# Expert-weight prefetch on the SP queue re-timed against the GpSimd scatter-adds in the mixture-of-experts phase

A Trainium2 kernel in raw Bass, reviewed for correctness before it was run.

## The reference

~~~python
import numpy as np
import jax
import jax.numpy as jnp
def _softmax(x, axis=-1):
    return jax.nn.softmax(x, axis=axis)
def _gelu(x):
    return jax.nn.gelu(x, approximate=True)
def _silu(x):
    return jax.nn.silu(x)
def _sigmoid(x):
    return jax.nn.sigmoid(x)
def _layernorm(x, axis=-1, eps=1e-05):
    m = jnp.mean(x, axis=axis, keepdims=True)
    v = jnp.var(x, axis=axis, keepdims=True)
    return (x - m) / jnp.sqrt(v + eps)
def _scatter_add(tgt, idx, src, axis=0):
    return tgt.at[idx].add(src)
def _segment_sum(src, seg, n):
    return jax.ops.segment_sum(src, seg, n)
kernel_name = 'mk_macaron_d1_jaxref_r8_9a9d88'
def setup_inputs(seed: int=0):
    np.random.seed(seed)
    _w = jnp.asarray
    def _L0_attn_setup():
        import jax, jax.numpy as jnp
        import numpy as np
        B, T, C = (2, 256, 256)
        NH, NKV, HD = (16, 8, 32)
        SOFTCAP = 50.0
        ROPE_BASE = 10000.0
        def _rotate_half(x):
            x1, x2 = (x[..., :x.shape[-1] // 2], x[..., x.shape[-1] // 2:])
            return jnp.concatenate((-x2, x1), axis=-1)
        def _rope_cos_sin(t, head_dim, dtype):
            inv_freq = 1.0 / ROPE_BASE ** (jnp.arange(0, head_dim, 2, dtype=jnp.int32).astype(jnp.float32) / head_dim)
            pos = jnp.arange(t, dtype=jnp.float32)
            freqs = pos[:, None] * inv_freq[None, :]
            emb = jnp.concatenate((freqs, freqs), axis=-1)
            return (jnp.cos(emb).astype(dtype)[None, None], jnp.sin(emb).astype(dtype)[None, None])
        key = jax.random.key(seed)
        ks = jax.random.split(key, 5)
        s = 0.02
        return {'X': jax.random.normal(ks[0], (B, T, C), dtype=jnp.float32), 'Wq': jax.random.normal(ks[1], (C, NH * HD), dtype=jnp.float32) * s, 'Wk': jax.random.normal(ks[2], (C, NKV * HD), dtype=jnp.float32) * s, 'Wv': jax.random.normal(ks[3], (C, NKV * HD), dtype=jnp.float32) * s, 'Wo': jax.random.normal(ks[4], (NH * HD, C), dtype=jnp.float32) * s}
    _L0_attn_in = _L0_attn_setup()
    def _L0_ffn_setup():
        import jax, jax.numpy as jnp
        import numpy as np
        B, S, H = (2, 256, 256)
        E, K, F = (32, 4, 176)
        FS = 704
        EPS = 1e-06
        CAP = 128
        key = jax.random.key(seed)
        ks = jax.random.split(key, 10)
        s = 0.02
        return {'hidden_states': jax.random.normal(ks[0], (B, S, H), jnp.float32), 'w_norm': 1.0 + 0.02 * jax.random.normal(ks[1], (H,), jnp.float32), 'w_router': s * jax.random.normal(ks[2], (H, E), jnp.float32), 'w_gate': s * jax.random.normal(ks[3], (E, H, F), jnp.float32), 'w_up': s * jax.random.normal(ks[4], (E, H, F), jnp.float32), 'w_down': s * jax.random.normal(ks[5], (E, F, H), jnp.float32), 'sw_gate': s * jax.random.normal(ks[6], (H, FS), jnp.float32), 'sw_up': s * jax.random.normal(ks[7], (H, FS), jnp.float32), 'sw_down': s * jax.random.normal(ks[8], (FS, H), jnp.float32), 'w_shared_gate': s * jax.random.normal(ks[9], (H, 1), jnp.float32)}
    _L0_ffn_in = _L0_ffn_setup()
    _d = {'L0_attn_X': _L0_attn_in['X'], 'L0_attn_Wq': _L0_attn_in['Wq'], 'L0_attn_Wk': _L0_attn_in['Wk'], 'L0_attn_Wv': _L0_attn_in['Wv'], 'L0_attn_Wo': _L0_attn_in['Wo'], 'L0_ffn_w_norm': _L0_ffn_in['w_norm'], 'L0_ffn_w_router': _L0_ffn_in['w_router'], 'L0_ffn_w_gate': _L0_ffn_in['w_gate'], 'L0_ffn_w_up': _L0_ffn_in['w_up'], 'L0_ffn_w_down': _L0_ffn_in['w_down'], 'L0_ffn_sw_gate': _L0_ffn_in['sw_gate'], 'L0_ffn_sw_up': _L0_ffn_in['sw_up'], 'L0_ffn_sw_down': _L0_ffn_in['sw_down'], 'L0_ffn_w_shared_gate': _L0_ffn_in['w_shared_gate']}
    _x0 = _d['L0_attn_X']
    _d['L0_attn_X'] = jax.random.normal(jax.random.fold_in(jax.random.key(seed), 1), (16, 256, 256), dtype=_x0.dtype)
    del _x0
    return _d
def reference(L0_attn_X, L0_attn_Wq, L0_attn_Wk, L0_attn_Wv, L0_attn_Wo, L0_ffn_w_norm, L0_ffn_w_router, L0_ffn_w_gate, L0_ffn_w_up, L0_ffn_w_down, L0_ffn_sw_gate, L0_ffn_sw_up, L0_ffn_sw_down, L0_ffn_w_shared_gate):
    def _L0_attn_ref(X, Wq, Wk, Wv, Wo):
        import jax, jax.numpy as jnp
        import numpy as np
        B, T, C = (2, 256, 256)
        NH, NKV, HD = (16, 8, 32)
        SOFTCAP = 50.0
        ROPE_BASE = 10000.0
        def _rotate_half(x):
            x1, x2 = (x[..., :x.shape[-1] // 2], x[..., x.shape[-1] // 2:])
            return jnp.concatenate((-x2, x1), axis=-1)
        def _rope_cos_sin(t, head_dim, dtype):
            inv_freq = 1.0 / ROPE_BASE ** (jnp.arange(0, head_dim, 2, dtype=jnp.int32).astype(jnp.float32) / head_dim)
            pos = jnp.arange(t, dtype=jnp.float32)
            freqs = pos[:, None] * inv_freq[None, :]
            emb = jnp.concatenate((freqs, freqs), axis=-1)
            return (jnp.cos(emb).astype(dtype)[None, None], jnp.sin(emb).astype(dtype)[None, None])
        b, t, c = X.shape
        n_rep = NH // NKV
        q = (X @ Wq).reshape(b, t, NH, HD).transpose(0, 2, 1, 3)
        k = (X @ Wk).reshape(b, t, NKV, HD).transpose(0, 2, 1, 3)
        v = (X @ Wv).reshape(b, t, NKV, HD).transpose(0, 2, 1, 3)
        cos, sin = _rope_cos_sin(t, HD, X.dtype)
        q = q * cos + _rotate_half(q) * sin
        k = k * cos + _rotate_half(k) * sin
        k = jnp.repeat(k, n_rep, axis=1)
        v = jnp.repeat(v, n_rep, axis=1)
        scale = 256.0 ** (-0.5)
        att = jnp.einsum('bhqd,bhkd->bhqk', q, k) * scale
        att = SOFTCAP * jnp.tanh(att / SOFTCAP)
        causal = jnp.tril(jnp.ones((t, t), dtype=bool))
        att = jnp.where(causal[None, None], att, -jnp.inf)
        att = jax.nn.softmax(att, axis=-1)
        y = jnp.einsum('bhqk,bhkd->bhqd', att, v)
        y = y.transpose(0, 2, 1, 3).reshape(b, t, NH * HD)
        return y @ Wo
    def _L0_ffn_ref(hidden_states, w_norm, w_router, w_gate, w_up, w_down, sw_gate, sw_up, sw_down, w_shared_gate):
        import jax, jax.numpy as jnp
        import numpy as np
        B, S, H = (2, 256, 256)
        E, K, F = (32, 4, 176)
        FS = 704
        EPS = 1e-06
        CAP = 128
        inp = hidden_states
        xf = inp.astype(jnp.float32)
        var = jnp.mean(xf * xf, axis=-1, keepdims=True)
        x = (w_norm * (xf * jax.lax.rsqrt(var + EPS))).astype(inp.dtype)
        Bq, Sq, Hq = x.shape
        x = x.reshape(-1, Hq)
        T = Bq * Sq
        logits = x @ w_router
        probs = jax.nn.softmax(logits.astype(jnp.float32), axis=-1)
        w_topk, sel = jax.lax.top_k(probs, K)
        w_topk = w_topk.astype(x.dtype)
        flat_e = sel.reshape(-1)
        order = jnp.argsort(flat_e)
        sorted_e = flat_e[order]
        counts = jnp.zeros((E,), jnp.int32).at[flat_e].add(1)
        starts = jnp.cumsum(counts) - counts
        pos = jnp.arange(T * K) - starts[sorted_e]
        tok = order // K
        valid = pos < CAP
        dest = jnp.where(valid, pos, CAP)
        buf = jnp.zeros((E, CAP + 1, Hq), x.dtype).at[sorted_e, dest].set(x[tok])
        buf = buf[:, :CAP]
        g = jnp.einsum('ech,ehf->ecf', buf, w_gate)
        u = jnp.einsum('ech,ehf->ecf', buf, w_up)
        y = jnp.einsum('ecf,efh->ech', jax.nn.silu(g) * u, w_down)
        wv = w_topk.reshape(-1)[order] * valid.astype(x.dtype)
        gath = y[sorted_e, jnp.minimum(pos, CAP - 1)]
        out = jnp.zeros((T, Hq), x.dtype).at[tok].add(gath * wv[:, None])
        sh = jax.nn.silu(x @ sw_gate) * (x @ sw_up) @ sw_down
        sh = jax.nn.sigmoid(x @ w_shared_gate) * sh
        out = out + sh
        return inp + out.reshape(Bq, Sq, Hq)
    x = L0_attn_X
    x = x + 0.5 * _L0_ffn_ref(_layernorm(x, axis=-1), L0_ffn_w_norm, L0_ffn_w_router, L0_ffn_w_gate, L0_ffn_w_up, L0_ffn_w_down, L0_ffn_sw_gate, L0_ffn_sw_up, L0_ffn_sw_down, L0_ffn_w_shared_gate)
    x = x + _L0_attn_ref(_layernorm(x, axis=-1), L0_attn_Wq, L0_attn_Wk, L0_attn_Wv, L0_attn_Wo)
    x = x + 0.5 * _L0_ffn_ref(_layernorm(x, axis=-1), L0_ffn_w_norm, L0_ffn_w_router, L0_ffn_w_gate, L0_ffn_w_up, L0_ffn_w_down, L0_ffn_sw_gate, L0_ffn_sw_up, L0_ffn_sw_down, L0_ffn_w_shared_gate)
    return x
_drawn_inputs = setup_inputs
def setup_inputs(seed=0):
    import zlib
    import numpy as np
    out = dict(_drawn_inputs(seed))
    spreads = {}
    factors = {'L0_attn_Wq': 8.0,
     'L0_attn_Wk': 8.0,
     'L0_attn_Wv': 3.769,
     'L0_attn_Wo': 3.772,
     'L0_ffn_w_norm': 8.0,
     'L0_ffn_w_router': 8.0,
     'L0_ffn_w_gate': 8.0,
     'L0_ffn_w_up': 8.0,
     'L0_ffn_w_down': 8.0,
     'L0_ffn_sw_gate': 6.956,
     'L0_ffn_sw_up': 6.87,
     'L0_ffn_sw_down': 6.856,
     'L0_ffn_w_shared_gate': 8.0}
    for name, (base, spread) in spreads.items():
        noise = np.random.default_rng([zlib.crc32(name.encode()), seed]).standard_normal(out[name].shape)
        drawn = base * np.exp(spread * noise) if base else spread * noise
        out[name] = jnp.asarray(drawn.astype(out[name].dtype))
    for name, factor in factors.items():
        out[name] = (out[name] * factor).astype(out[name].dtype)
    return out
~~~

## The kernel before

This version passed the check below.

Parts that the change does not touch are left out, as marked.

~~~python
from contextlib import ExitStack
import numpy as np
import concourse.bass as bass
from concourse import mybir
P = 128
F32 = mybir.dt.float32
F32R = mybir.dt.float32r
BF16 = mybir.dt.bfloat16
I32 = mybir.dt.int32
U32 = mybir.dt.uint32
ALU = mybir.AluOpType
ACT = mybir.ActivationFunctionType
AX = mybir.AxisListType
SEQS, SEQ, C = 16, 256, 256
T = SEQS * SEQ
KC = C // P
HEADS, KV_HEADS, HD = 16, 8, 32
REP = HEADS // KV_HEADS
E, TOPK, FE = 32, 4, 176
FS = 704
CAP = 128
LN_EPS, RMS_EPS = 1e-5, 1e-6
BLK = 512
NB = T // BLK
TJ = BLK // P
MT = 6
LAST = FS - 5 * P
GU = 2 * MT - 1
RW = E + 2
PAD = P
UNDERFLOW = -104.0
SOFTCAP = 50.0
QK_SCALE = 256.0 ** -0.5
FD = FE // 2
HELD_W = 4
HELD_ROWS = 6
HELD_Y = 4
HELD_X = 4
ZW = C + E
HELD_F = 3
STORES = (2,) * (HELD_X - 1) + (TJ, 1)
LAST_ORDER = (2, 3, 0, 1)
TILES = T // P
WARM = 36
# ... lines 45 to 61 left out
class SharedWeights:
# ... lines 63 to 88 left out
    def load_up(self, sp):
        sp.dma_start(self.up[:], self.ins["sw_up"].rearrange("(k p) f -> p k f", p=P)).then_inc(self.up_loaded, 16)
    def load_down(self, sp):
        sp.dma_start(self.down[:, 0:MT - 1, :], self.ins["sw_down"][0:(MT - 1) * P, :].rearrange("(c p) n -> p c n", p=P)
                     ).then_inc(self.down_loaded, 16)
# ... lines 94 to 230 left out
def setup(nc, m, ins, front, weights, scratch, sem):
# ... lines 232 to 244 left out
    def on_sync(sp):
# ... lines 246 to 256 left out
        weights.load_up(sp)
        weights.load_down(sp)
        sp.wait_ge(made, 2)
        for rows in (m.z_rows, m.acc1, m.acc2):
# ... lines 261 to 311 left out
    def rows_cleared(pool):
        pool.wait_ge(cleared, 3 * 16)
    begin = Stage([])
    begin.on_sync, begin.on_gpsimd, begin.on_tensor = on_sync, on_gpsimd, on_tensor
    begin.on_scalar, begin.on_vector = on_scalar, on_vector
    begin.router_split, begin.rows_cleared = router_split, rows_cleared
    return begin
def ffn(nc, m, tag, acc, front, ins, attention_next=False):
    ctx = ExitStack()
    with ctx:
        def sb(name, shape, dt, scope=ctx):
            return scope.enter_context(nc.sbuf_tensor(f"{name}_{tag}", shape, dt))
        def psum(name, shape):
            return ctx.enter_context(nc.psum_tensor(f"{name}_{tag}", shape, F32))
        signals = []
        begun = {}
        def sem(name, total=0):
            if name not in m.shared:
                m.shared[name] = (nc.alloc_semaphore(name=name), total)
                signals.append(m.shared[name][0])
                begun[signals[-1]] = 0
            else:
                begun[m.shared[name][0]] = m.shared[name][1]
            return m.shared[name][0]
        def reached(engine, signal, value):
            engine.wait_ge(signal, begun.get(signal, 0) + value)
        def at_least(engine, signal, value):
            if value > 0:
                reached(engine, signal, value)
        ROUTES = ((0, 1, 2), (2, 3, 4), (4, 5, 6), (6, 7, None))
        MERGED = 4
        LEAD = 16
        EARLY = 3
        HALVES, THIRDS = 2, 3
        PIECES = GU * HALVES + TJ * THIRDS
        LAST_PIECE = (NB - MERGED) * PIECES
        COMBINED = NB - 1
        SPLITS_FROM = LEAD + 5 * E // 2
        COMBINE_AT = [LAST_PIECE - 12, LAST_PIECE - 9, LAST_PIECE - 7]
        x = front.x
        x_hi = sb("x_hi", [P, HELD_X - 1, KC, BLK], F32R)
        x_lo = sb("x_lo", [P, HELD_X - 1, KC, BLK], F32R)
        gathered_rows = sb("rows", [P, HELD_ROWS, ZW], F32)
        slots = sb("slots", [P, E], I32)
        start = sb("start", [P, E8], F32)
        end = sb("end", [P, E8], F32)
        local = sb("local", [P, 2, 4], F32)
        token = sb("token", [P, 2, 4], F32)
        sb("apart", [P, E8 * P], mybir.dt.uint8)
        weights, attention_weights = None, None
        with ExitStack() as until_routed:
            z = sb("z", [P, 2, TJ, C], F32, until_routed)
            x_hi_fourth = sb("x_hi_fourth", [P, KC, BLK], F32R, until_routed)
            x_lo_fourth = sb("x_lo_fourth", [P, KC, BLK], F32R, until_routed)
            base_fourth = sb("base_fourth", [P, TJ, C], F32, until_routed)
            probs = sb("probs", [P, 2, TJ, E], F32, until_routed)
            if attention_next:
                weights = SharedWeights(nc, m, ins, lambda name, shape, dt: sb(name, shape, dt, until_routed), sem)
        in_tile = sb("in_tile", [P, E8, P], BF16)
        to_end = sb("to_end", [P, E8, P], BF16)
        below = sb("below", [P, 2, 4, P - 1], BF16)
        xT = sb("xT", [P, 2, KC, CAP], F32)
        silu_e = sb("silu_e", [P, 2, FE], F32)
        prod = sb("prod", [P, 2, FE], F32)
        prodT = sb("prodT", [FD, 2, 2, CAP], F32)
        y = sb("y", [P, HELD_Y, C], F32)
        w_down = sb("w_down", [FD, HELD_W, 2, C], F32)
        if attention_next:
            attention_weights = AttentionWeights(nc, m, ins, sb, sem)
        w_gu = sb("w_gu", [P, HELD_W, 2, KC, FE], F32)
        half_gate = sb("half_gate", [P, NB, TJ], F32)
        base = sb("base", [P, HELD_X, TJ, C], F32)
        if attention_next:
            attention_weights.q = sb("raw_q", [P, KC, HEADS * HD], F32)
            attention_weights.list_splits()
        x_hi_third = sb("x_hi_third", [P, KC, BLK], F32R)
        x_lo_third = sb("x_lo_third", [P, KC, BLK], F32R)
        warm = sb("warm", [P, 1], F32)
        logitsT = sb("logitsT", [P, BLK], F32)
        row_max = sb("row_max", [P, TJ], F32)
        d = sb("d", [P, TJ, E], F32)
        top = sb("top", [P, TJ, 8], F32)
        top_at = sb("top_at", [P, TJ, 8], U32)
        top_f = sb("top_f", [P, TOPK, TJ], F32)
        chosen = sb("chosen", [P, TJ * TOPK, E], BF16)
        exps = sb("exps", [P, TJ, E], F32)
        gate_in = sb("gate_in", [P, TJ], F32)
        exp_gate = sb("exp_gate", [P, TJ], F32)
        total = sb("total", [P, TJ], F32)
        inv_total = sb("inv_total", [P, TJ], F32)
        gate_den = sb("gate_den", [P, TJ], F32)
        counts = sb("counts", [P, 2, P], BF16)
        silu = sb("silu", [P, 2, BLK], F32)
        act_gu = sb("act_gu", [P, 2, BLK], F32)
        a_hi = sb("a_hi", [P, MT, BLK], F32R)
        a_lo = sb("a_lo", [P, MT - 1, BLK], F32R)
        rank = sb("rank", [P, E8, P], BF16)
        absent = sb("absent", [P, 2, 4], F32)
        begin = setup(nc, m, ins, front, weights, act_gu, sem) if attention_next else None
        spare = w_gu[:].rearrange("p n a k f -> p (n a k f)")[:, 0:2 * TJ * C].rearrange("p (q j c) -> p q j c", q=2, j=TJ)
        x_hi = [x_hi[:, n] for n in range(HELD_X - 1)] + [x_hi_third[:], x_hi_fourth[:]]
        x_lo = [x_lo[:, n] for n in range(HELD_X - 1)] + [x_lo_third[:], x_lo_fourth[:]]
        base = [base[:, n] for n in range(HELD_X)] + [base_fourth[:]]
        back = [x[:, 0], x[:, 1], spare[:, 0], spare[:, 1]]
        zT = [psum(f"zT{k}", [P, BLK]) for k in range(KC)]
        small = psum("small", [P, BLK])
        logits = small[:, 0:TJ * RW].rearrange("p (j e) -> p j e", e=RW)
        upto = small[:, 256:256 + P]
        starts = small[:, 0:E8]
        gu = [psum(f"gu{n}", [P, BLK]) for n in range(3)]
        down = [psum(f"down{n}", [P, 2, C]) for n in range(2)]
        xT_ps = zT[0][:, 0:KC * CAP].rearrange("p (k c) -> p k c", k=KC)
        prodT_ps = zT[0][0:FD, KC * CAP:].rearrange("p (k c) -> p k c", k=2)
        gu_ps = zT[1][:, 0:2 * FE].rearrange("p (a f) -> p a f", a=2)
        y_ps = gu[2][:, 0:C]
        z_ready = sem("z_ready", TJ * NB)
        base_ready = sem("base_ready", TJ * NB)
        z_stored = [sem(f"z_stored{n}", 16 * (NB // 2)) for n in range(2)]
        probs_stored = [sem(f"probs_stored{n}", 16 * (NB // 2)) for n in range(2)]
        zT_ready = sem("zT_ready", KC * NB)
        hi_ready = sem("hi_ready", KC * NB)
        lo_ready = sem("lo_ready", KC * NB)
        lT_ready = sem("lT_ready", NB)
        lT_taken = sem("lT_taken", NB)
        logits_ready = sem("logits_ready", NB)
        top_ready = sem("top_ready", NB)
        chosen_ready = sem("chosen_ready", NB)
        exps_ready = sem("exps_ready", 2 * NB)
        warmed = sem("warmed", NB)
        probs_ready = sem("probs_ready", NB)
        pos_ready = sem("pos_ready", NB)
        counted = sem("counted", NB)
        counts_stored = [sem(f"counts_stored{n}", 16 * (NB // 2)) for n in range(2)]
        rank_loaded = sem("rank_loaded", 16 * 4)
        starts_ready = sem("starts_ready", 1)
        list_step = sem("list_step", 3 + 2 * (E // 4))
        in_tile_ready = sem("in_tile_ready", 1)
        listed_ready = sem("listed_ready", E // 4)
        lists_ready = sem("lists_ready", E // 4)
        gu_ready = sem("gu_ready", GU * NB)
        silu_ready = sem("silu_ready", MT * NB)
        prod_ready = sem("prod_ready", MT * NB)
        a_hi_ready = sem("a_hi_ready", MT * NB)
        a_lo_ready = sem("a_lo_ready", MT * NB)
        down_ready = sem("down_ready", 2 * (NB - 1) + TJ)
        out_ready = sem("out_ready", TJ * NB)
        out_stored = [sem(f"out_stored{n}", 16 * STORES[n]) for n in range(HELD_X + 1)]
        base_stored = sem("base_stored", 16 * (NB - MERGED))
        reloaded = [sem(f"reloaded{n}", 16) for n in range(NB - MERGED)]
        combined = sem("combined", COMBINED - MERGED)
        w_gu_loaded = [sem(f"w_gu_loaded{n}", 32 * (E // HELD_W)) for n in range(HELD_W)]
        w_down_loaded = [sem(f"w_down_loaded{n}", 16 * (E // HELD_W)) for n in range(HELD_W)]
        gathered = [sem(f"gathered{n}", 16 * len(range(n, E, HELD_ROWS))) for n in range(HELD_ROWS)]
        xT_ready = sem("xT_ready", E)
        xT_copied = sem("xT_copied", E)
        gu_done = sem("gu_done", E)
        silu_done = sem("silu_done", E)
        prod_done = sem("prod_done", E)
        prodT_ready = sem("prodT_ready", E)
        prodT_copied = sem("prodT_copied", E)
        y_ready = sem("y_ready", E)
        y_scaled = sem("y_scaled", E)
        added = sem("added", 16 * E)
        def block_rows(dram, b):
            return dram[b * BLK:(b + 1) * BLK, :].rearrange("(j p) c -> p j c", p=P)
        def held(b):
            return {MERGED - 1: HELD_X, NB - 1: HELD_X - 1}.get(b, b % HELD_X)
        def down_bank(b, j):
            if b < NB - 1:
                return down[j // 2][:, j % 2, :]
            return (down[0][:, 0, :], down[1][:, 0, :], gu[2][:, 0:C], small[:, 0:C])[j]
        def gu_bank(b, c):
            return gu[c % 3] if b < MERGED else gu[c % 2]
        def listed(r):
            bank = gu[2] if r == 1 else small
            return bank[:].rearrange("p (n t) -> p n t", t=P)
        def piece_of(p):
            return MERGED + p // PIECES, p % PIECES
        def pieces_beside(e):
            first = LEAD + 2 * e + e // 2
            return range(first, first + 2 + e % 2)
        behind_experts = pieces_beside(E - 1)[-1] + 1
        def product_at(i):
            if i == GU * HALVES - 1:
                return MT - 1
            return (i - 3) // 4 if i < GU * HALVES and i % 4 == 3 else None
        pe, act, dve = nc.tensor, nc.scalar, nc.vector
        def turn(r):
            at_least(pe, lT_taken, r)
            for j in range(TJ):
                reached(pe, z_ready, TJ * r + j + 1)
                for k in range(KC):
                    last = nc.tensor.transpose(zT[k][:, j * P:(j + 1) * P], z[:, r % 2, j, k * P:(k + 1) * P], m.ident[:])
                    if j == TJ - 1:
                        last.then_inc(zT_ready, 1)
        def first_router():
            for k in range(KC):
                reached(pe, hi_ready, k + 1)
                nc.tensor.matmul(down[0][:].rearrange("p j c -> p (j c)"), m.router_hi[:, k, :], x_hi[0][:, k, :],
                                 start=k == 0, stop=False)
                nc.tensor.matmul(down[0][:].rearrange("p j c -> p (j c)"), m.router_lo[:, k, :], x_hi[0][:, k, :],
                                 start=False, stop=False)
            for k in range(KC):
                reached(pe, lo_ready, k + 1)
                last = nc.tensor.matmul(down[0][:].rearrange("p j c -> p (j c)"), m.router_hi[:, k, :], x_lo[0][:, k, :],
                                        start=False, stop=k == KC - 1)
            last.then_inc(lT_ready, 1)
        def router(r):
            h = held(r)
            for k in range(KC):
                reached(pe, lo_ready, KC * r + k + 1)
                last = split_matmul(nc, zT[0][:], m.router_hi[:, k, :], m.router_lo[:, k, :], x_hi[h][:, k, :],
                                    x_lo[h][:, k, :], k == 0, k == KC - 1)
            last.then_inc(lT_ready, 1)
        def make_z(r, pieces=range(TJ)):
            q, h = r % 2, r % HELD_F
            reached(act, front.scales_ready, r + 1)
            at_least(act, zT_ready, KC * (r - 1))
            at_least(act, z_stored[q], 16 * (r // 2))
            for j in pieces:
                nc.scalar.activation(z[:, q, j, :], front.blocks[h][:, j, :], ACT.Identity,
                                     bias=front.z_shift[:, h, j:j + 1],
                                     scale=front.z_scale[:, h, j:j + 1]).then_inc(z_ready, 1)
        def x_hi_parts(r):
            h = held(r)
            if MERGED <= r < NB - 1:
                reached(act, gu_ready, GU * (r - MERGED + 1))
            for k in range(KC):
                reached(act, zT_ready, r * KC + k + 1)
                nc.scalar.activation(x_hi[h][:, k, :], zT[k][:], ACT.Copy, scale=m.w_norm[:, k:k + 1]).then_inc(hi_ready, 1)
        def x_lo_parts(r):
            for k in range(KC):
                reached(dve, hi_ready, r * KC + k + 1)
                dve.scalar_tensor_tensor(out=x_lo[held(r)][:, k, :], in0=zT[k][:], scalar=m.w_norm[:, k:k + 1],
                                         in1=x_hi[held(r)][:, k, :].bitcast(F32), op0=ALU.mult,
                                         op1=ALU.subtract).then_inc(lo_ready, 1)
        def input_split(pe):
            reached(pe, lo_ready, KC)
        def on_sync(sp, before, following):
            def load_x(r):
                at_least(sp, z_ready, TJ * (r - HELD_F + 1))
                at_least(sp, base_ready, TJ * (r - HELD_F + 1))
# ... lines 554 to 559 left out
                reached(sp, z_ready, TJ * (r + 1))
                sp.dma_start(block_rows(m.z_rows, r)[:, :, 0:C], z[:, r % 2]).then_inc(z_stored[r % 2], 16)
            def store_probs(r):
                reached(sp, probs_ready, r + 1)
                sp.dma_start(block_rows(m.z_rows, r)[:, :, C:ZW], probs[:, r % 2]).then_inc(probs_stored[r % 2], 16)
            def store_base(r):
                reached(sp, base_ready, TJ * (r + 1))
                sp.dma_start(block_rows(acc, r), base[held(r)]).then_inc(base_stored, 16)
            def store_out(b):
                if b < MERGED:
                    reached(sp, out_ready, TJ * (b + 1))
                else:
                    reached(sp, combined, b - MERGED + 1)
                sp.dma_start(block_rows(acc, b), base[held(b)]).then_inc(out_stored[held(b)], 16)
            def store_last(n):
                b, j = NB - 1, LAST_ORDER[n]
                reached(sp, out_ready, TJ * b + n + 1)
                sp.dma_start(block_rows(acc, b)[:, j:j + 1], base[held(b)][:, j:j + 1]).then_inc(out_stored[held(b)], 16)
            def reload(b):
                sp.dma_start(back[b - MERGED], block_rows(acc, b)).then_inc(reloaded[b - MERGED], 16)
            def load_ranks():
                for q in range(2):
                    reached(sp, counts_stored[q], 16 * (NB // 2))
                    reached(sp, z_stored[q], 16 * (NB // 2))
                for g in range(4):
                    sp.dma_start(rank[g * TILES:(g + 1) * TILES], m.counts[:, g * E8:(g + 1) * E8, :]
                                 ).then_inc(rank_loaded, 16)
            def load_gate_up(e):
                for half, name in enumerate(("w_gate", "w_up")):
                    sp.dma_start(w_gu[:, e % HELD_W, half, :, :], ins[name][e].rearrange("(p k) f -> p k f", k=KC)
                                 ).then_inc(w_gu_loaded[e % HELD_W], 16)
            def load_down(e):
                sp.dma_start(w_down[:, e % HELD_W, :, :], ins["w_down"][e].rearrange("(p k) n -> p k n", k=2)
                             ).then_inc(w_down_loaded[e % HELD_W], 16)
            def slot(b, f, r, s):
                if s is not None:
                    load_x(s + 1)
                store_counts(f)
                store_probs(f)
                if b > 0:
                    store_base(b + 3)
                if s is not None:
                    if s + 2 < NB:
                        load_x(s + 2)
                    store_z(s)
                if r == NB - 1:
                    for e in range(EARLY):
                        load_gate_up(e)
                store_counts(r)
                if r == NB - 1:
                    load_ranks()
                if s is not None and s + 1 < NB:
                    store_z(s + 1)
                store_probs(r)
                store_out(b)
            if begin:
                begin.on_sync(sp)
                load_x(2)
            store_z(0)
            store_z(1)
            if before:
                before.wait_stored(sp)
            if attention_weights:
                attention_weights.load_tables(sp)
            for b in range(MERGED):
                slot(b, *ROUTES[b])
            store_base(NB - 1)
            reached(sp, out_stored[HELD_X], 16)
            for q in range(2):
                reached(sp, z_stored[q], 16 * (NB // 2))
                reached(sp, probs_stored[q], 16 * (NB // 2))
            for e in range(HELD_W):
                if e == EARLY - 1:
                    reached(sp, gathered[1], 16)
                if e >= EARLY:
                    load_gate_up(e)
                load_down(e)
            for e in range(HELD_W, E):
                reached(sp, gu_done, e - HELD_W + 1)
                load_gate_up(e)
                reached(sp, y_ready, e - HELD_W + 1)
                load_down(e)
            if attention_weights:
                attention_weights.load_projections(sp)
            reached(sp, added, 16 * E)
            if following:
                for b in range(2):
                    following.load_norm(sp, b)
            for b in range(MERGED, NB):
                reload(b)
            if following:
                for b in range(2, following.held):
                    following.load_norm(sp, b)
            for b in range(MERGED, COMBINED):
                store_out(b)
            for n in range(TJ):
                store_last(n)
            for n in range(HELD_X):
                reached(sp, out_stored[n], 16 * STORES[n])
            if following:
                sp.sem_inc(following.ffn_stored, 1)
        def on_gpsimd(pool, before, following):
            def make_base(r):
                q = r % HELD_F
                reached(pool, front.base_scales_ready, r + 1)
                if MERGED <= r < NB - 1:
                    reached(pool, out_stored[held(r)], 16)
                for j in range(TJ):
                    pool.tensor_scalar(base[held(r)][:, j, :], front.blocks[q][:, j, :], front.base_scale[:, q, j:j + 1],
                                       front.base_shift[:, q, j:j + 1], ALU.mult, ALU.add).then_inc(base_ready, 1)
            def gather(e):
                n = e % HELD_ROWS
                reached(pool, lists_ready, e // 4 + 1)
                at_least(pool, y_scaled, e - HELD_ROWS + 1)
                pool.indirect_dma_start(
                    out=gathered_rows[:, n, :], out_offset=None, in_=m.z_rows,
                    in_offset=bass.IndirectOffsetOnAxis(ap=slots[:, e:e + 1], axis=0),
                    bounds_check=last_row, oob_is_err=False).then_inc(gathered[n], 16)
            def add(e):
                at_least(pool, added, 16 * e)
                reached(pool, y_scaled, e + 1)
                pool.indirect_dma_start(
                    out=acc, out_offset=bass.IndirectOffsetOnAxis(ap=slots[:, e:e + 1], axis=0),
                    in_=y[:, e % HELD_Y, :], in_offset=None, compute_op=ALU.add,
                    bounds_check=last_row, oob_is_err=True).then_inc(added, 16)
            last_row = pool.to_reg(T + PAD - 1)
            if begin:
                begin.on_gpsimd(pool)
            if before:
                before.last_output(pool)
                make_base(0)
                make_base(1)
                front.scales(pool, 2)
                make_base(2)
            else:
                make_base(0)
                front.scales(pool, 1)
                weights.high_down(pool)
                make_base(1)
                front.scales(pool, 2)
                make_base(2)
            for r in range(3, NB - 2):
                front.scales(pool, r)
                make_base(r)
            for r in range(NB - 2, NB):
                front.scales(pool, r)
            for r in range(NB - 2, NB):
                make_base(r)
            for q in range(2):
                reached(pool, z_stored[q], 16 * (NB // 2))
                reached(pool, probs_stored[q], 16 * (NB // 2))
            if begin:
                begin.rows_cleared(pool)
            for e in range(HELD_ROWS):
                gather(e)
            for b in range(MERGED):
                reached(pool, out_stored[held(b)], 16)
            reached(pool, base_stored, 16 * (NB - MERGED))
            for e in range(E):
                add(e)
                if e + HELD_ROWS < E:
                    gather(e + HELD_ROWS)
        def on_tensor(pe, before, following):
            def turn_logits(r):
                reached(pe, lT_taken, r + 1)
                at_least(pe, counted, r)
                for j in range(TJ):
                    last = nc.tensor.transpose(logits[:, j, :], logitsT[0:RW, j * P:(j + 1) * P], m.ident[0:RW, 0:RW])
                last.then_inc(logits_ready, 1)
            def count(r):
                reached(pe, chosen_ready, r + 1)
                for k in range(TOPK):
                    last = nc.tensor.matmul(upto[:], chosen[:, k * TJ:(k + 1) * TJ, :].rearrange("p j e -> p (j e)"),
                                            m.upto[:], start=k == 0, stop=k == TOPK - 1)
                last.then_inc(pos_ready, 1)
            def tile_starts():
                reached(pe, counted, NB)
                reached(pe, rank_loaded, 16 * 4)
                nc.tensor.matmul(starts, m.earlier[:], rank[:, :, P - 1], start=True, stop=True).then_inc(starts_ready, 1)
            def find(r):
                reached(pe, in_tile_ready, 1)
                at_least(pe, lists_ready, r if r > 2 else r - 1)
                for n in range(4):
                    g, e = divmod(r * 4 + n, E8)
                    at = slice(g * TILES, (g + 1) * TILES)
                    last = nc.tensor.matmul(listed(r)[:, n, :], in_tile[at, e, :], rank[at, e, :], start=True, stop=True)
                last.then_inc(listed_ready, 1)
            def gate_up(b, c, k):
                if k == 0:
                    if weights and b == 0:
                        reached(pe, weights.lo_made, c + 1 if c < GU - 1 else GU + 1)
                    behind = 3 if b < MERGED else 2
                    if c < behind:
                        at_least(pe, prod_ready, MT * b)
                    elif (c - behind) % 2 == 0:
                        reached(pe, silu_ready, b * MT + (c - behind) // 2 + 1)
                    else:
                        reached(pe, prod_ready, b * MT + (c - behind) // 2 + 1)
                last = split_matmul(nc, gu_bank(b, c)[:], m.gu_hi[:, k, c, :], m.gu_lo[:, k, c, :],
                                    x_hi[held(b)][:, k, :], x_lo[held(b)][:, k, :], k == 0, k == KC - 1)
                if k == KC - 1:
                    last.then_inc(gu_ready, 1)
            def down_proj(b, j, mts):
                bank = down_bank(b, j)
                if mts[0] == 0:
                    if b < NB - 1:
                        at_least(pe, out_ready, TJ * (b - 1) + 2 * (j // 2 + 1))
                    else:
                        reached(pe, out_ready, TJ * b)
                        reached(pe, y_scaled, E)
                        reached(pe, lists_ready, E // 4)
                    if weights and b == 0 and j == 0:
                        reached(pe, weights.lo_made, weights.total)
                at = slice(j * P, (j + 1) * P)
                for mt in mts:
                    if j == (0 if b < NB - 1 else 2):
                        reached(pe, a_lo_ready, b * MT + mt + 1)
                    if mt < MT - 1:
                        last = split_matmul(nc, bank, a_hi[:, mt, at], a_lo[:, mt, at], m.down_hi[:, mt, :],
                                            m.down_lo[:, mt, :], mt == 0, False)
                    else:
                        nc.tensor.matmul(bank, a_hi[:, mt, at], m.down_hi[:, mt, :], start=False, stop=False)
                        last = nc.tensor.matmul(bank, a_hi[:, mt, at], m.down_lo[:, mt, :], start=False, stop=True)
                if mts[-1] == MT - 1 and (j % 2 == 1 or b == NB - 1):
                    last.then_inc(down_ready, 1)
            def down_block(b):
                for mts in (range(MT - 1), range(MT - 1, MT)):
                    for j in (0, 2):
                        down_proj(b, j, mts)
                if b == MERGED - 1:
                    tile_starts()
                down_proj(b, 1, range(MT))
                down_proj(b, 3, range(MT))
            def chunk(b, c):
                for k in range(KC):
                    gate_up(b, c, k)
            def slot(b, f, r, s):
                chunk(b, 0)
                turn_logits(f)
# ... lines 799 to 872 left out
            def gate_up_expert(e):
                n = e % HELD_W
                reached(pe, w_gu_loaded[n], 32 * (e // HELD_W + 1))
                at_least(pe, prod_done, e)
                reached(pe, xT_copied, e + 1)
# ... lines 878 to 888 left out
            def down_expert(e):
                n = e % HELD_W
                reached(pe, w_down_loaded[n], 16 * (e // HELD_W + 1))
                reached(pe, prodT_copied, e + 1)
                if e == 0:
                    reached(pe, lists_ready, 2)
                at_least(pe, y_scaled, e)
                for k in range(2):
                    last = nc.tensor.matmul(y_ps, prodT[:, e % 2, k, :], w_down[:, n, k, :], start=k == 0, stop=k == 1)
                last.then_inc(y_ready, 1)
            if before:
                slot_behind(*ROUTES[0])
# ... lines 901 to 925 left out
        def on_scalar(act, before, following):
# ... lines 927 to 1040 left out
            def scale(e):
                reached(act, y_ready, e + 1)
                at_least(act, added, 16 * (e - HELD_Y + 1))
                nc.scalar.activation(y[:, e % HELD_Y, :], y_ps, ACT.Copy,
# ... lines 1045 to 1073 left out
        def on_vector(dve, before, following):
# ... lines 1075 to 1321 left out
            def copy_products(e):
                reached(dve, prodT_ready, e + 1)
                at_least(dve, y_ready, e - 1)
                dve.tensor_copy(prodT[:, e % 2], prodT_ps).then_inc(prodT_copied, 1)
            if before:
# ... lines 1327 to 1369 left out
def attention(nc, m, src, dst, before):
    ctx = ExitStack()
    with ctx:
        def sb(name, shape, dt):
            return ctx.enter_context(nc.sbuf_tensor(f"{name}_at", shape, dt))
        def psum(name, shape):
            return ctx.enter_context(nc.psum_tensor(f"{name}_at", shape, F32))
        signals = []
        def sem(name):
            signals.append(nc.alloc_semaphore(name=f"{name}_at"))
            return signals[-1]
        QT = SEQ // P
        GROUPS = 2
        UNITS = GROUPS * QT
        PIECES = 3
        JH = 4
        PIECE_BANK = (1, 0, 0, 1)
        W = REP * SEQ
        HELD = 6
# ... lines 1389 to 1405 left out
        BLOCKS = W // HD
# ... lines 1407 to 1450 left out
        inv_ready = sem("inv_ready")
        y_ready = sem("y_ready")
        y_hi_ready = sem("y_hi_ready")
        y_lo_ready = sem("y_lo_ready")
# ... lines 1455 to 1619 left out
        def take_values(b, g, engine=act, copy=nc.scalar.copy):
            engine.wait_ge(pv_done, b * UNITS + QT * (g + 1))
            if isinstance(b, int) and b == 0 and g == 0:
                engine.wait_ge(ffn_stored, 1)
            at_least(engine, y_ready, b * GROUPS + (g - 1))
            copy(pv_sb[:, g, :], pv[:]).then_inc(taken, 1)
        def y_hi_part(b, g, engine=act, copy=nc.scalar.copy):
            engine.wait_ge(y_ready, b * GROUPS + g + 1)
            at_least(engine, out_ready, b)
            copy(y_hi[:, g, :], y[:, g, :]).then_inc(y_hi_ready, 1)
# ... lines 1630 to 1750 left out
        def divide(b, g):
            dve.wait_ge(inv_ready, b * GROUPS + g + 1)
            dve.wait_ge(taken, b * GROUPS + g + 1)
            dve.tensor_tensor(y[:, g, :], pv_sb[:, g, :], inv_den[:], ALU.mult).then_inc(y_ready, 1)
        def y_lo_part(b, g):
            dve.wait_ge(y_hi_ready, b * GROUPS + g + 1)
# ... lines 1757 to 1947 left out
def build(nc, ins, out):
    m = Memory()
    ctx = ExitStack()
    with ctx:
        def sb(name, shape, dt):
            return ctx.enter_context(nc.sbuf_tensor(name, shape, dt))
# ... lines 1954 to 1979 left out
        m.z_rows = nc.dram_tensor("z_rows", [T + PAD, ZW], F32, kind="Internal").ap()
        m.counts = nc.dram_tensor("counts", [TILES, E, P], BF16, kind="Internal").ap()
        m.acc1 = nc.dram_tensor("acc1", [T + PAD, C], F32, kind="Internal").ap()
        m.x2 = nc.dram_tensor("x2", [T, C], F32, kind="Internal").ap()
# ... lines 1984 to 2008 left out
        def tools(stack, signals, tag):
            def sem(name):
                signals.append(nc.alloc_semaphore(name=f"{name}_{tag}"))
                return signals[-1]
            return lambda name, shape, dt: stack.enter_context(nc.sbuf_tensor(f"{name}_{tag}", shape, dt)), sem
# ... lines 2014 to 2025 left out
NAMES = {"X": "L0_attn_X", "Wq": "L0_attn_Wq", "Wk": "L0_attn_Wk", "Wv": "L0_attn_Wv", "Wo": "L0_attn_Wo",
# ... lines 2027 to 2029 left out
def rotary_tables():
    inv_freq = (np.float32(1.0) / np.float32(10000.0) ** (np.arange(0, HD, 2, dtype=np.float32) / np.float32(HD)))
    freqs = np.arange(SEQ, dtype=np.float32)[:, None] * inv_freq.astype(np.float32)[None, :]
    angle = np.tile(np.concatenate((freqs, freqs), axis=-1).T, (P // HD, 1))
    sign = np.tile(np.repeat(np.array([-1.0, 1.0], np.float32), HD // 2), P // HD)[:, None]
    return np.cos(angle).astype(np.float32), (np.sin(angle) * sign).astype(np.float32)
def kernel(**inputs):
# ... lines 2037 to 2042 left out
    ins = {name: nc.dram_tensor(f"in_{name}", a.shape, mybir.dt.from_np(a.dtype), kind="ExternalInput").ap()
           for name, a in arrays.items()}
    out = nc.dram_tensor("out", [T + PAD, C], F32, kind="ExternalOutput").ap()
# ... lines 2046 to 2049 left out
~~~

## The change

The expert weight loads for experts 4 to 31 should be issued behind the accumulate-DMA of the expert four places earlier, so that the bulky loads do not get in front of that scatter-add on the shared DMA engines. After each `add(e)` the GpSimd engine runs a one-element `memset` of `tick`, which raises `weights_due` once the engine has got past the add. SP waits for that count, then loads the down weights first and the gate and up weights second, keeping the existing `y_ready` and `gu_done` waits.

~~~diff
--- before.py
+++ after.py
@@ -386,8 +386,9 @@
             attention_weights.list_splits()
         x_hi_third = sb("x_hi_third", [P, KC, BLK], F32R)
         x_lo_third = sb("x_lo_third", [P, KC, BLK], F32R)
         warm = sb("warm", [P, 1], F32)
+        tick = sb("tick", [1, 1], F32)
         logitsT = sb("logitsT", [P, BLK], F32)
         row_max = sb("row_max", [P, TJ], F32)
         d = sb("d", [P, TJ, E], F32)
         top = sb("top", [P, TJ, 8], F32)
@@ -471,8 +472,9 @@
         prodT_copied = sem("prodT_copied", E)
         y_ready = sem("y_ready", E)
         y_scaled = sem("y_scaled", E)
         added = sem("added", 16 * E)
+        weights_due = sem("weights_due", E - HELD_W)
         def block_rows(dram, b):
             return dram[b * BLK:(b + 1) * BLK, :].rearrange("(j p) c -> p j c", p=P)
         def held(b):
             return {MERGED - 1: HELD_X, NB - 1: HELD_X - 1}.get(b, b % HELD_X)
@@ -634,12 +636,13 @@
                 if e >= EARLY:
                     load_gate_up(e)
                 load_down(e)
             for e in range(HELD_W, E):
+                reached(sp, weights_due, e - HELD_W + 1)
+                reached(sp, y_ready, e - HELD_W + 1)
+                load_down(e)
                 reached(sp, gu_done, e - HELD_W + 1)
                 load_gate_up(e)
-                reached(sp, y_ready, e - HELD_W + 1)
-                load_down(e)
             if attention_weights:
                 attention_weights.load_projections(sp)
             reached(sp, added, 16 * E)
             if following:
@@ -716,8 +719,10 @@
                 reached(pool, out_stored[held(b)], 16)
             reached(pool, base_stored, 16 * (NB - MERGED))
             for e in range(E):
                 add(e)
+                if e + HELD_W < E:
+                    pool.memset(tick[:], 0.0).then_inc(weights_due, 1)
                 if e + HELD_ROWS < E:
                     gather(e + HELD_ROWS)
         def on_tensor(pe, before, following):
             def turn_logits(r):
~~~

## The check

The check is the build for the chip, then a run in the instruction-level simulator with its race detector on. The run must end, and the outputs must be finite and agree with the reference within bounds. The ways it can end:

A. it passes
B. a data race: two accesses to the same memory (SBUF, PSUM or DRAM) that nothing orders, a PSUM bank conflict among them
C. a semaphore race: a wait that different increments can meet, or an increment or clear that is not ordered with a wait and can change what the wait sees
D. deadlock or hang: instructions wait on each other for ever, whether the build finds the cycle, the simulator stops, or the run times out
E. NaN or inf turns up in an output or on the way
F. wrong values: finite, but they differ from the reference by more than the check allows
G. a read of memory that was never written or still holds another tile's data, or an access out of bounds
H. the build refuses the kernel: no space, an operand or instruction that the hardware rules do not allow, or a check of the builder such as low-precision accumulation
I. the chip stops the program with an error

## The review, before the run

**Counts.** Pool increments `weights_due` when `e + HELD_W < E`, that is for e = 0..27, giving 28. SP waits for `e - HELD_W + 1` with e = 4..31, giving 1..28. The declared total is `E - HELD_W` = 28. The second `ffn` call therefore starts from `begun` = 28 and waits for 29..56. Pool alone increments and SP alone waits. The last increment of each call is consumed by SP's last wait, so nothing is left in flight for a later clear.

**Weight buffers.** `load_down(e)` still follows `y_ready >= e-3`, so PE has finished reading `w_down[e % 4]`. `load_gate_up(e)` still follows `gu_done >= e-3`. Only the order of the two loads changed. `w_gu_loaded` and `w_down_loaded` are per slot, with unchanged amounts (32 and 16). A slot's next load cannot start before its previous load was waited for. Safe.

**Deadlock.** Expert e's loads now need `add(e-4)` issued.
- That add needs `y_scaled >= e-3` and `added >= 16*(e-4)`, so only experts up to e-4 are involved.
- `xT` and `prodT` have two buffers and `gate_up_expert` waits `prod_done >= e`, so PE cannot run four experts ahead.
- Experts 0..3 are loaded before the loop. `add(0)` waits for `out_stored` and `base_stored`, whose DMAs SP issued before this loop.
- Pool runs `gather(e+5)` before `add(e)`, so `lists_ready` must reach (e+5)//4+1 first. `add(3)` sits behind `gather(8)`, which needs 3 lists, and expert 7's weights now depend on it. Previously `scale(7)` already waited for add 3 through `added, 16 * (e - HELD_Y + 1)`, so the new edge is only slightly tighter. The placement of `find` on PE is not visible.
- `load_projections` now comes after `add(27)`. `SPLITS_FROM` = 16 + 80 = 96, and `behind_experts` is also 96, so the splits sit behind the experts. No cycle appears.

**The `tick` buffer.** This place deserves the least trust. There are 28 writes to one address with no reader and no wait between neighbours. The only semaphore path from memset e back to Pool runs through expert e+4, so memset e and memset e+1 are ordered by program order alone.
- Both come from one engine and touch partition 0, so one Q7 core serves both. The Trainium skill (GPSIMD Engine Reference) describes its stale-read hazard for partitions that a different core wrote, which is not this case.
- Nothing reads stale bytes, and every write stores 0.0.
- A detector that demanded a semaphore for same-engine write-after-write would report it. Plain in-order writes are the more likely reading.

**Reuse of `tick`'s address by attention.** Memset 27 precedes SP's loads for expert 31. Those precede PE's expert 31, then `scale(31)` on ACT and `copy_products(31)` on DVE. Later users of those bytes are therefore ordered after it.

**Layout.** `tick` is inserted after `warm`, so `logitsT` to `absent` move while everything below stays, including the region shared with `until_routed`. If the allocator packs tightly, the move is 4 bytes. All later tensors are multiples of 16 bytes. Alignment for F32, U32 and BF16 holds. A padded slot would move them further. The SBUF total looks nearly full, and the sizes of `m` and `front` are not shown, so a few extra bytes carry a small build risk.

**Semaphore budget.** `ffn` uses about 70 names with this one, shared between both calls. The skill's overview gives 256 on the core, of which some are reserved; one more should likely fit.

**Numerics and shapes.** No arithmetic changes. `add` and `gather` keep their order and waits. `tick[:]` is a legal [1, 1] SBUF memset and is never read.

Chances: A 68%, B 14%, C 3%, D 6%, E 0.5%, F 2%, G 1%, H 5%, I 0.5%.

Forecast: A

## The result

The version failed with a data race.

~~~text
RaceCondition: Single-core race (core 0)
WRITE(tick_1) without proper synchronization with prior op WRITE(tick_1) which is Pool instruction #119, but this WRITE is only synchronized with Pool instructions through #111.
Prior Instruction I-942 :  PL Memset out=[dt.float32@tick_1_set:[[1, 1], [1, 1]]] mode=Const constant=0  update:S[weights_due]++1
Current Instruction I-949 :  PL Memset out=[dt.float32@tick_1_set:[[1, 1], [1, 1]]] mode=Const constant=0  update:S[weights_due]++1
~~~

## The repair

A later version passed the same check. Against the failing version:

~~~diff
--- before.py
+++ after.py
@@ -381,19 +381,19 @@
         w_gu = sb("w_gu", [P, HELD_W, 2, KC, FE], F32)
         half_gate = sb("half_gate", [P, NB, TJ], F32)
         base = sb("base", [P, HELD_X, TJ, C], F32)
         if attention_next:
             attention_weights.q = sb("raw_q", [P, KC, HEADS * HD], F32)
             attention_weights.list_splits()
         x_hi_third = sb("x_hi_third", [P, KC, BLK], F32R)
         x_lo_third = sb("x_lo_third", [P, KC, BLK], F32R)
         warm = sb("warm", [P, 1], F32)
-        tick = sb("tick", [1, 1], F32)
+        tick = sb("tick", [1, E], F32)
         logitsT = sb("logitsT", [P, BLK], F32)
         row_max = sb("row_max", [P, TJ], F32)
         d = sb("d", [P, TJ, E], F32)
         top = sb("top", [P, TJ, 8], F32)
         top_at = sb("top_at", [P, TJ, 8], U32)
         top_f = sb("top_f", [P, TOPK, TJ], F32)
         chosen = sb("chosen", [P, TJ * TOPK, E], BF16)
         exps = sb("exps", [P, TJ, E], F32)
         gate_in = sb("gate_in", [P, TJ], F32)
@@ -715,19 +715,19 @@
                 begin.rows_cleared(pool)
             for e in range(HELD_ROWS):
                 gather(e)
             for b in range(MERGED):
                 reached(pool, out_stored[held(b)], 16)
             reached(pool, base_stored, 16 * (NB - MERGED))
             for e in range(E):
                 add(e)
                 if e + HELD_W < E:
-                    pool.memset(tick[:], 0.0).then_inc(weights_due, 1)
+                    pool.memset(tick[:, e:e + 1], 0.0).then_inc(weights_due, 1)
                 if e + HELD_ROWS < E:
                     gather(e + HELD_ROWS)
         def on_tensor(pe, before, following):
             def turn_logits(r):
                 reached(pe, lT_taken, r + 1)
                 at_least(pe, counted, r)
                 for j in range(TJ):
                     last = nc.tensor.transpose(logits[:, j, :], logitsT[0:RW, j * P:(j + 1) * P], m.ident[0:RW, 0:RW])
                 last.then_inc(logits_ready, 1)
~~~

## Which parts matter

Each of these was run through the same check:

- only the part of the repair at lines 390 to 390 (from `tick = sb("tick", [1, 1], F32)`) of the failing version: failed with a data race, as before
- only the part of the repair at lines 724 to 724 (from `pool.memset(tick[:], 0.0).then_inc(weights_due, 1)`) of the failing version: was refused by the build ("IndexError: slice (Some(1), Some(2), None) for dimension 1 is out of range [0, 1] for [1, 1] /   line 2027, in build: run(ffn_before, middle, last) /   line 1998, in run: @block.gpsimd")

## Why

The fault is `pool.memset(tick[:], 0.0).then_inc(weights_due, 1)` inside `for e in range(E)`, together with `tick = sb("tick", [1, 1], F32)`. The loop runs the memset for e = 0..27. Each of those trips writes the same four bytes, and no wait puts one trip's write after the one before it.

Memset e completes by raising `weights_due`, and only SP waits on that semaphore. Between memset e and memset e+1, Pool's waits are these:
- `gather(e + HELD_ROWS)`, which runs for e up to 25, waits for `lists_ready` and for `y_scaled` at e+1.
- `add(e+1)` waits for `added` at 16*(e+1). That is the completion of add e, which Pool issued before memset e.
- `add(e+1)` waits for `y_scaled` at e+2, which means expert e+1 is done.

Expert e+1's weights, from expert 4 on, were loaded after SP saw `weights_due` at e-2, which is the increment of memset e-3. So the newest memset that this path shows complete at memset e+1 is memset e-3, and for e below 3 it shows none. Memset e precedes memset e+1 by program order alone.

The message says exactly that. The second `WRITE(tick_1)` is synchronized with Pool only through #111, while the earlier memset is #119. Both printed instructions are Pool memsets with `update:S[weights_due]++1`.

The instruction names, I-942 and I-949, leave six between them. Two waits and a DMA in `gather`, then two waits and a DMA in `add`, make six. That fits neighbouring trips if each takes one name, but the numbering rule is not shown. Which trip was reported, and which instruction #111 is, the evidence does not settle.

The repair has two lines, and both are needed. `tick = sb("tick", [1, E], F32)` gives 32 columns, and `tick[:, e:e + 1]` gives trip e its own column. No two memsets in a call then share a byte.

The part runs bear this out:
- With the wider tile alone, `tick[:]` still makes each of the 28 memsets write all 32 columns, and the race stays.
- With the slice alone, the build refuses: at e = 1 the slice 1:2 lies outside a dimension of size 1.

The repair adds no ordering. It removes the shared bytes, and with them the need for ordering. That is a real cure of the overlap. Nothing ever reads `tick`, so no result was at stake.

The rest of the change has nothing to do with the failure. The swapped order of `load_down` and `load_gate_up`, the wait on `weights_due` and its total of `E - HELD_W` all remain in the version that passed. Whether the new timing of the weight loads helps speed is shown by no run here.

A wait by Pool on `weights_due` before each memset after the first would order the writes instead; not run.

## On a chip

Most likely only the checker objects. All uses of `tick` are in the change: every write stores 0.0 and nothing reads it, so the order in which the writes land cannot alter a result. This rests on the code; no chip run is shown.

## The review in hindsight

The review found the right place, called `tick` the least trusted, and worked out that the only semaphore path from memset e leads to memset e+4. It then chose A, giving B 14%.

The step that went wrong is "Plain in-order writes are the more likely reading." It assumed, without checking, that the detector credits program order on one engine. The support offered was that nothing reads stale bytes and that one Q7 core serves partition 0. Those points speak to harm on a chip. The check asks whether anything orders two accesses to the same memory.

The warning signs were at hand before any run. The GPSIMD page cited for stale reads also says that completion gates whatever waits on the instruction's semaphore and does not hold back the next Pool instruction. The increment goes to SP alone, and the review's own path left memsets e and e+1 without a semaphore between them. With manual synchronization, that left only program order between the two writes, and the review had no evidence that the detector would accept it.

## What to carry to other kernels

When an instruction is added only to raise a semaphore, treat its dummy output as a real buffer. If a loop on Pool writes the same bytes on each trip, find the wait or the explicit drain that orders trip e+1 after trip e; this race detector did not accept program order on Pool, even for a constant that nobody reads. Giving each trip its own bytes passed here, and it took both the wider tile and the per-trip slice.
